# A change to a kernel

A Trainium2 kernel in raw Bass. Each change is traced through the code before it is run; then its result is given, and at the end why.

## The inputs

From the reference program:

~~~python
kernel_name = 'mk_gnn_ffn_d1_gnn_r32_94fe14'
~~~

The reference program's inputs, by name, type and shape:

~~~text
x: float32 [625, 512]
src: int32 [20000]
dst: int32 [20000]
L0_gnn_W: float32 [512, 512]
L0_gnn_b_w: float32 [512]
L0_gnn_a: float32 [1024]
L0_gnn_b_a: float32 []
L0_ffn_Wr: float32 [512, 8]
L0_ffn_br: float32 [8]
L0_ffn_W1: float32 [8, 512, 512]
L0_ffn_b1: float32 [8, 512]
L0_ffn_W2: float32 [8, 512, 512]
L0_ffn_b2: float32 [8, 512]
~~~

## The kernel

This version passes the check below. Parts that the changes do not touch are left out, as marked.

~~~python
from contextlib import ExitStack
import concourse.bass as bass
from concourse import mybir
F32 = mybir.dt.float32
BF16 = mybir.dt.bfloat16
F32R = mybir.dt.float32r
I32 = mybir.dt.int32
U32 = mybir.dt.uint32
ALU = mybir.AluOpType
ACT = mybir.ActivationFunctionType
AX_X = mybir.AxisListType.X
N = 625
D = 512
E = 20000
NE = 8
NB = 5
BP = N // NB
KB = D // 128
EPS = 1e-5
SLOPE = 0.2
MAX_W = 3e38
MIN_DEN = 1e-38
CH = 125
# ... lines 24 to 44 stand in the diff
RB = 8
XW = 112
RING = RB * BAT
OHW = SW + WC
CAP = 128
ROUNDS = -(-N // CAP)
# ... lines 51 to 63 stand in the diff
NO_TOKEN = 1 << 20
SPLIT_FROM = 0
# ... lines 66 to 73 stand in the diff
        offset = {}
        def sb(name, shape, dt=F32):
            offset[name] = -(-nc.sbuf_base // 32) * 32
            return ctx.enter_context(nc.sbuf_tensor(name, shape, dt))
        def over(host, skip, name, shape):
            return nc.alloc_sbuf_tensor_at(name, shape, F32R, offset=offset[host] + 4 * skip)
        def sem(name):
            return ctx.enter_context(nc.semaphore(name))
        rows = sb("rows", [BP, NB, ROW])
        xn = sb("xn", [BP, NB, D])
        xnT = sb("xnT", [128, KB, N])
        hx = sb("hx", [BP, NB, HXW])
        wexp_xsT = sb("wexp_xsT", [128, NB * NP])
        wexp = wexp_xsT[0:BP, :].rearrange("p (k n) -> p k n", k=NB)
        wt_fill = sb("wt_fill", [128, NB * NP])
        fill = wt_fill[:, 0:ROW]
        wt = wt_fill[0:BP, :].rearrange("p (k n) -> p k n", k=NB)
        diag_tile = sb("diag_tile", [BP, N])
        diag = diag_tile[:, 0:N].rearrange("p (k n) -> p k n", k=NB)
        sd_all = diag_tile[:, 0:N]
        sd_low = sb("sd_low", [BP, N])
        wg = sb("wg", [128, KB, HXW])
# ... lines 96 to 106 stand in the diff
        b1T = sb("b1T", [128, NE * KB])
        col_rows = sb("col_rows", [3 * KB, 128])
        cols = sb("cols", [128, 3 * KB])
        a_dst, a_src, b_col = (cols[:, i * KB:(i + 1) * KB] for i in range(3))
        wr_rows = wt_fill[0:KB, 1024:1024 + 128 * NE]
        w1_sb = sb("w1_sb", [128, WBUF, KB, D])
        w2_sb = sb("w2_sb", [128, WBUF, KB, D])
# ... lines 114 to 132 left out
        key_d = sb("key_d", [128, 2, NCH, 2], BF16)
        outside_k = sb("outside_k", [128, 2, NCH], BF16)
        shift = sb("shift", [128, NCH])
        iota_b = sb("iota_b", [128, 128], BF16)
        iota_g = sb("iota_g", [128, GW])
        gen_b = edge_gen[:, 0:GW // 2].bitcast(BF16)
        gen_a = edge_gen[:, GW // 2:GW // 2 + SW // 2].bitcast(BF16)
        ones_f = sb("ones_f", [128, 128])
        ones_b = sb("ones_b", [128, 128], BF16)
# ... lines 142 to 149 stand in the diff
        rstd1 = sb("rstd1", [BP, NB])
        vare = sb("vare", [BP, 2, NB])
        std1 = sb("std1", [BP, NB])
        base_l = sb("base_l", [BP, NB, NE])
# ... lines 154 to 174 left out
        xs_dram = nc.dram_tensor("xs_dram", [NE * CAP, ROW], F32, kind="Internal").ap()
        pairs = [ctx.enter_context(nc.psum_tensor(f"pair{i}", [128, 2, 512], F32)) for i in range(4)]
        pb = [pairs[i // 2][:, i % 2, :] for i in range(8)]
# ... lines 178 to 189 stand in the diff
        sdst_last = pb[7][:, 0:BP]
        count_bank = [pb[4], pb[5], pb[0], pb[1], pb[2], pb[3], pb[4]]
        gen_bank = pb[4]
        agg_pair = [pairs[3], pairs[0]]
        rank_bank = pb[4]
        over_sum = pb[3][0:1, 64:65]
        xsT_bank = [pb[2], pb[1]]
        near_bank = [pb[2], pb[5]]
        l1_bank = [(pb[3], pb[4]), (pb[5], pb[6])]
        l2_bank = [pb[7], pb[0]]
        x_loaded = [sem(f"x_loaded{b}") for b in range(NB)]
# ... lines 201 to 206 stand in the diff
        bias_loaded = sem("bias_loaded")
        ba_loaded = sem("ba_loaded")
        br_loaded = sem("br_loaded")
# ... lines 210 to 215 left out
        consts_made = sem("consts_made")
# ... lines 217 to 219 left out
        keys_copied = sem("keys_copied")
        src_paired = sem("src_paired")
        key_d_made = sem("key_d_made")
        bad_made = sem("bad_made")
# ... lines 224 to 228 left out
        xnT_ready = sem("xnT_ready")
# ... lines 230 to 236 left out
        b1_copied = sem("b1_copied")
        wr_centred = sem("wr_centred")
        cols_turned = sem("cols_turned")
        cols_copied = sem("cols_copied")
        w_turned = sem("w_turned")
# ... lines 242 to 255 stand in the diff
        base_scaled = sem("base_scaled")
        minus_br_made = sem("minus_br_made")
        x2_ready = sem("x2_ready")
# ... lines 259 to 265 left out
        h_done = sem("h_done")
        h_copied = sem("h_copied")
# ... lines 268 to 303 left out
        y_ready = sem("y_ready")
        out_written = sem("out_written")
        block = ctx.enter_context(nc.Block())
# ... lines 307 to 313 stand in the diff
        def _(sp):
            def load_x(b):
                sp.dma_start(rows[0:XW, b, 0:D], x[b * BP:b * BP + XW, :]).then_inc(x_loaded[b], 16)
            sp.dma_start(edge_i[:, 0, :, :], src.rearrange("(p h c) -> p h c", h=2, c=CH)).then_inc(edges_loaded, 16)
            sp.dma_start(rows[XW:BP, :, 0:D],
                         x.rearrange("(b p) n -> p b n", p=BP)[XW:BP, :, :]).then_inc(x_tail_loaded, 16)
            load_x(0)
            load_x(1)
            for k in range(2):
                sp.dma_start(wg[:, 2 * k:2 * k + 2, H0:H0 + D],
# ... lines 324 to 329 stand in the diff
            sp.dma_start(xs_dram.rearrange("(e p) r -> p e r", p=CAP),
                         fill[:, :].unsqueeze(1).to_broadcast([128, NE, ROW])).then_inc(fill_stored, 16)
            def load_weights(r, e):
                n = r * NE + e
                if not (isinstance(n, int) and n < WBUF):
                    sp.wait_ge(l2_done, n - WBUF + 1)
                sp.dma_start(w1_sb[:, e % WBUF, :, :],
                             w1[e].rearrange("(k p) f -> p k f", p=128)).then_inc(w_loaded[e], 16)
                sp.dma_start(w2_sb[:, e % WBUF, :, :],
                             w2[e].rearrange("(k p) f -> p k f", p=128)).then_inc(w_loaded[e], 16)
            def load_slots(r):
                sp.wait_ge(rows_scattered, (r + 1) * (16 * NB))
                for e in (2, 0, 3, 1, *range(4, NE)):
                    sp.dma_start(xs[:, e, :], xs_dram[e * CAP:(e + 1) * CAP, :]).then_inc(xs_loaded[e], 16)
            for e in range(WBUF):
                load_weights(0, e)
            sp.wait_ge(wt_done, NG)
            sp.dma_start(b2_bc, b2.partition_broadcast(128)).then_inc(b2_loaded, 16)
# ... lines 348 to 350 left out
            sp.wait_ge(over_flag, 1)
            more = sp.value_load(flags[0:1, 1:2])
            with sp.If(more != 0):
                with sp.Fori(1, ROUNDS) as r:
                    for e in range(WBUF):
                        load_weights(r, e)
                    sp.wait_ge(out_written, r * (16 * NE))
# ... lines 358 to 361 left out
        def _(pool):
            chain = [0]
            def link(ins):
                chain[0] += 1
                ins.then_inc(pool_chain, 1)
                pool.wait_ge(pool_chain, chain[0])
            nc.gpsimd.memset(ones_f[:, :], 1.0).then_inc(ones_made, 1)
            link(nc.gpsimd.memset(ident[:, :], 0.0))
            nc.gpsimd.affine_select(out=ident[:, :], in_=ident[:, :], compare_op=ALU.not_equal, fill=1.0,
# ... lines 371 to 414 stand in the diff
            for b in range(2, NB):
                inv_std(b)
            nc.gpsimd.memset(zeros_b[:, :], 0.0)
            nc.gpsimd.memset(ones_b[:, :], 1.0).then_inc(consts_made, 1)
            pool.wait_ge(wx_copied, 1)
            nc.gpsimd.memset(wexp[:, :, N:NP], 0.0).then_inc(consts_made, 1)
            pool.wait_ge(br_loaded, 16)
# ... lines 422 to 428 stand in the diff
                           allow_small_or_imprecise_dtypes=True)
            nc.gpsimd.iota(iota_g[:, :], pattern=[[1, GW]], base=0, channel_multiplier=0,
                           allow_small_or_imprecise_dtypes=True)
            link(nc.gpsimd.memset(lower[:, :], 1.0))
            nc.gpsimd.affine_select(out=lower[:, :], in_=lower[:, :], compare_op=ALU.is_gt, fill=0.0,
                                    base=0, pattern=[[1, BP]], channel_multiplier=-1).then_inc(consts_made, 1)
            def inv_std2(b):
                pool.wait_ge(var_ready, NB + b + 1)
                link(nc.gpsimd.tensor_tensor(rows[:, b, RSTD:RSTD + 1], vare[:, 1, b:b + 1], minus_half[:, :], ALU.pow))
                pool.sem_inc(rstd_ready, 1)
                nc.gpsimd.tensor_scalar(shift1[:, 1, b:b + 1], rows[:, b, MEAN:MEAN + 1], rows[:, b, RSTD:RSTD + 1],
                                        -1.0, ALU.mult, ALU.mult).then_inc(shift_ready, 1)
            slot_bound = pool.to_reg(NE * CAP - 1)
            token_bound = pool.to_reg(N - 1)
            def scatter_rows(r, b):
                pool.wait_ge(slots_ready, r * NB + b + 1)
                pool.sem_inc(pool_gate, 1)
# ... lines 446 to 449 left out
            def scatter_out(r):
                for e in range(NE):
                    pool.wait_ge(y_ready, r * NE + e + 1)
                    pool.sem_inc(pool_gate, 1)
# ... lines 454 to 475 left out
        def _(act):
            act.dma_start(edge_i[:, 1, :, :], dst.rearrange("(p h c) -> p h c", h=2, c=CH)).then_inc(edges_loaded, 16)
            act.dma_start(wr_rows[:, :], w_r.rearrange("(k p) e -> k (p e)", p=128)).then_inc(wr_loaded, 16)
            act.dma_start(col_rows[0:2 * KB, :], a.rearrange("(k p) -> k p", p=128)).then_inc(cols_loaded, 16)
            act.dma_start(col_rows[2 * KB:3 * KB, :], b_w.rearrange("(k p) -> k p", p=128)).then_inc(cols_loaded, 16)
            act.wait_ge(ones_made, 1)
            nc.scalar.activation(warm[:, :], ones_f[0:BP, 0:1], ACT.Exp)
            def normalise_block(b):
                act.wait_ge(rstd_ready, b + 1)
                nc.scalar.activation(xn[:, b, :], rows[:, b, 0:D], ACT.Identity, bias=shift1[:, 0, b:b + 1],
                                     scale=rstd1[:, b:b + 1]).then_inc(xn_ready, 1)
            def copy_xnT(b):
                act.wait_ge(xn_turned, b + 1)
                nc.scalar.copy(xnT[:, :, b * BP:(b + 1) * BP],
                               turn_bank[b % 2][:, 0:KB * BP].rearrange("p (k n) -> p k n", k=KB)).then_inc(xnT_ready, 1)
# ... lines 491 to 502 stand in the diff
                for i in range(2):
# ... lines 504 to 516 stand in the diff
            act.wait_ge(keys_copied, 1)
            nc.scalar.copy(key_d[0:CH, 0, :, :], keyT[0:CH, 0, :].unsqueeze(2).to_broadcast([CH, NCH, 2])).then_inc(src_paired, 1)
            act.wait_ge(cols_turned, 1)
            nc.scalar.copy(cols[:, :], cols_ps).then_inc(cols_copied, 1)
            act.wait_ge(wr_turned, 1)
            nc.scalar.copy(wr_sb[:, :, :], wrT_ps.rearrange("p (e k) -> p k e", e=NE)).then_inc(wr_copied, 1)
            normalise_block(0)
# ... lines 524 to 555 stand in the diff
                nc.scalar.activation(diag[:, k, :], ident[0:BP, 0:BP], ACT.Copy,
                                     scale=hx[:, k, SD:SD + 1]).then_inc(diag_ready, 1)
            def exp_leaky(k):
                act.wait_ge(leaky_made, k + 1)
                nc.scalar.activation(wexp[:, k, 0:N], wexp[:, k, 0:N], ACT.Exp,
                                     bias=hx[:, k, SS_LOW:SS_LOW + 1]).then_inc(wexp_ready, 1)
            act.wait_ge(sdst_done, 1)
# ... lines 563 to 574 stand in the diff
                if e < 2:
                    act.wait_ge(h_done, 2 * NB)
                else:
                    act.wait_ge(l2_done, e - 1)
                nc.scalar.copy(w2_hi[e % 2][:, :, :], w2_sb[:, e % WBUF, :, :]).then_inc(w2_hi_made, 1)
            high_w2(0)
            high_w2(1)
            def normalise_row(b):
                act.wait_ge(shift_ready, b + 1)
                nc.scalar.activation(xn[:, b, :], rows[:, b, 0:D], ACT.Identity, bias=shift1[:, 1, b:b + 1],
                                     scale=rows[:, b, RSTD:RSTD + 1]).then_inc(xn2_ready, 1)
            def gate(b):
                act.wait_ge(lmin_ready, b + 1)
                nc.scalar.activation(gate_e[:, b, :], lg[:, b, :], ACT.Exp, bias=lmin[:, b:b + 1], scale=-1.0,
                                     accum_out=gsum[:, b:b + 1]).then_inc(gates_exp, 1)
# ... lines 590 to 615 left out
            def relu(r, e):
# ... lines 617 to 619 left out
                for f in range(2):
                    last = nc.scalar.activation(h1T[:, e % 2, f, :], l1_bank[e % 2][0][:, f * CAP:(f + 1) * CAP], ACT.Relu,
                                                bias=b1T[:, e * KB + f:e * KB + f + 1])
                    if isinstance(r, int) and e in SPLIT:
                        last = nc.scalar.activation(h1_hi[:, e % 2, f, :], l1_bank[e % 2][0][:, f * CAP:(f + 1) * CAP],
                                                    ACT.Relu, bias=b1T[:, e * KB + f:e * KB + f + 1])
                last.then_inc(relu_act, 1)
# ... lines 627 to 633 left out
        def _(dve):
            chain = [0]
            def link(ins):
                chain[0] += 1
                ins.then_inc(dve_chain, 1)
                dve.wait_ge(dve_chain, chain[0])
            def make_keys():
                dve.wait_ge(edges_loaded, 2 * 16)
                link(nc.vector.tensor_copy(edge_f[:, :, :, :], edge_i[:, :, :, :]))
                srcf, dstf, hi = edge_f[:, 0, :, :], edge_f[:, 1, :, :], hi_f[:, :, :]
                link(nc.vector.tensor_scalar(hi, srcf, float(BP // 2), 1.0 / BP, ALU.subtract, ALU.mult))
                link(nc.vector.tensor_scalar(hi, hi, ROUND, ROUND, ALU.add, ALU.subtract))
                nc.vector.scalar_tensor_tensor(key_f[:, 0, :, :], hi, -float(BP), srcf, ALU.mult, ALU.add)
                nc.vector.scalar_tensor_tensor(key_f[:, 1, :, :], dstf, float(NB), hi, ALU.mult,
                                               ALU.add).then_inc(keys_made, 1)
            def block_stats(b):
                dve.wait_ge(x_loaded[b], 16)
# ... lines 651 to 662 stand in the diff
            block_stats(1)
            dve.wait_ge(keys_copied, 1)
            dve.wait_ge(consts_made, BANDS)
            nc.vector.tensor_tensor(key_d[0:CH, 1, :, :], keyT[0:CH, 1, :].unsqueeze(2).to_broadcast([CH, NCH, 2]),
                                    shift[0:CH, :].unsqueeze(2).to_broadcast([CH, NCH, 2]),
                                    ALU.subtract).then_inc(key_d_made, 1)
            dve.wait_ge(key_d_made, 1)
            dve.wait_ge(src_paired, 1)
            def onehots(q):
                n = min(BAT, NCH - q * BAT)
# ... lines 673 to 683 stand in the diff
                at = bass.ds(g * GN, GN)
                dve.wait_ge(*ready)
                nc.vector.scalar_tensor_tensor(wt[:, :, at], wexp[:, :, at], MAX_W,
                                               ps[0:BP, 0:GW].rearrange("p (n k) -> p k n", k=NB),
                                               ALU.min, ALU.mult).then_inc(done, 1)
            def weigh_band(g):
                weigh(g, (counts_done, g + 1), count_bank[g], wt_done)
            def leaky(k):
# ... lines 692 to 707 stand in the diff
                for k in LEAKY_AT.get(q, ()):
                    leaky(k)
                for g in WEIGH.get(q, ()):
                    if g == 0:
                        dve.wait_ge(consts_made, PADDING)
# ... lines 713 to 715 left out
            for g in range(WEIGHED, NG):
# ... lines 717 to 719 left out
            with dve.If(outside != 0):
                dve.wait_ge(wt_done, NG)
                dve.wait_ge(consts_made, ORDER)
                dve.sem_inc(gen_used, 1)
                dve.sem_inc(gen_wt, 1)
                with dve.Fori(0, NG) as g:
                    with dve.Fori(0, NCH) as c:
                        dve.wait_ge(gen_used, g * NCH + c + 1)
# ... lines 728 to 731 left out
                    nc.vector.tensor_scalar(keyT[0:CH, 1, :], keyT[0:CH, 1, :], -float(GW), None, ALU.add).then_inc(gen_wt, 1)
# ... lines 733 to 737 left out
            def add_gnn(b):
# ... lines 739 to 748 left out
                else:
                    dve.wait_ge(agg_half, 1)
                    invert_den(b)
                    for t in range(2):
# ... lines 753 to 755 left out
                        ins = nc.vector.scalar_tensor_tensor(half, pair[0:BP, t, AGG0:AGG0 + HALF], rden, half, ALU.mult, ALU.add)
# ... lines 757 to 896 left out
        def _(pe):
            def keep_busy(n, bank):
                for _ in range(n):
                    nc.tensor.matmul(bank[:, 0:128], ones_f[:, :], ones_f[:, :], start=True, stop=True,
                                     skip_group_check=True)
# ... lines 902 to 904 left out
            def turn_keys():
                pe.wait_ge(keys_made, 1)
                for s in range(2):
                    for h in range(2):
                        at = s * NCH + h * EP
                        last = nc.tensor.transpose(key_bank[0:CH, at:at + EP], key_f[:, s, h, :], ident[0:EP, 0:EP])
                last.then_inc(keys_turned, 1)
            def turn_x(b):
                pe.wait_ge(xn_ready, b + 1)
                if b >= 2:
                    pe.wait_ge(xnT_ready, b - 1)
                for k in range(KB):
                    last = nc.tensor.transpose(turn_bank[b % 2][:, k * BP:(k + 1) * BP], xn[:, b, k * 128:(k + 1) * 128],
                                               ident[0:BP, 0:BP])
                last.then_inc(xn_turned, 1)
            def turn_columns():
                pe.wait_ge(cols_loaded, 2 * 16)
                nc.tensor.transpose(cols_ps, col_rows[:, :], ident[0:3 * KB, 0:3 * KB]).then_inc(cols_turned, 1)
            def turn_wr():
                pe.wait_ge(wr_loaded, 16)
                for e in range(NE):
                    last = nc.tensor.transpose(wrT_ps[:, e * KB:(e + 1) * KB],
                                               wr_rows[:, :].rearrange("k (p e) -> k e p", e=NE)[:, e, :], ident[0:KB, 0:KB])
                last.then_inc(wr_turned, 1)
            def sum_wr():
                pe.wait_ge(wr_copied, 1)
                for k in range(KB):
                    last = nc.tensor.matmul(wr_ps, ones_f[:, :], wr_sb[:, k, :], start=(k == 0), stop=(k == KB - 1),
                                            skip_group_check=True)
                last.then_inc(wr_summed, 1)
            def turn_b1():
                pe.wait_ge(b1_loaded, 16)
                pe.wait_ge(w_turn_copied, KB)
                nc.tensor.transpose(b1_ps, b1_rows[:, :], ident[0:NE * KB, 0:NE * KB]).then_inc(b1_turned, 1)
            def turn_w(j):
                for k in range(2):
                    pe.wait_ge(wg_loaded[k], 16)
                if j >= 2:
                    pe.wait_ge(w_turn_copied, j - 1)
                for k in range(KB):
# ... lines 945 to 1025 stand in the diff
                elif g == 1:
                    pe.wait_ge(wx_copied, 1)
                elif g == 2:
                    pe.wait_ge(bad_flag, 1)
                elif g < NG - 1:
                    pe.wait_ge(h_copied, len(HALVES))
                elif g == NG - 1:
                    pe.wait_ge(wt_done, 1)
            opened = set()
            def count(c):
# ... lines 1036 to 1044 stand in the diff
                    if g not in opened:
                        opens_bank(g)
                    ins = nc.tensor.matmul(count_bank[g][0:SW, c0 - g * GW:c1 - g * GW], ring[0:CH, s, 0:SW],
                                           ring[0:CH, s, SW + c0 - lo:SW + c1 - lo], start=g not in opened, stop=False,
                                           skip_group_check=True)
                    opened.add(g)
                    if g == g0 and after > g0:
                        ins.then_inc(counts_done, 1)
                        if g1 == g0 and c % BAT == BAT - 1:
                            pe.sem_inc(onehots_free, 1)
                    elif g == g1 and c % BAT == BAT - 1:
                        ins.then_inc(onehots_free, 1)
            def aggregate(b, k):
                if k == 0:
                    pe.wait_ge(wt_done, min(-(-BP * (b + 1) // GN), NG))
                    if b == 0:
                        pe.wait_ge(h_copied, 2 * NB)
                        pe.wait_ge(sd_ready, 2)
                    elif b == 1:
                        pe.wait_ge(wt_done, 4)
                    else:
                        pe.wait_ge(raw_ready, b - 1)
                last = multiply(b, k)
                if k == NB - 1:
# ... lines 1069 to 1075 stand in the diff
                return multiply_half(b, k, 1)
            for c in range(NCH):
                count(c)
                if c % BAT == BAT - 1:
                    if c // BAT == SPREAD_AT:
# ... lines 1081 to 1086 stand in the diff
            pe.wait_ge(bad_flag, 1)
            outside = pe.value_load(flags[0:1, 0:1])
            with pe.If(outside != 0):
                pe.wait_ge(wt_done, NG)
                with pe.Fori(0, NG) as g:
                    pe.wait_ge(gen_wt, g * 2 + 1)
                    nc.tensor.matmul(gen_bank[:, :], zeros_b[:, 0:128], zeros_b[:, :], start=True, stop=False,
                                     skip_group_check=True)
                    with pe.Fori(0, NCH) as c:
                        pe.wait_ge(gen_made, g * NCH + c + 1)
                        nc.tensor.matmul(gen_bank[0:SW, 0:GW], gen_a[0:CH, :], gen_b[0:CH, :], start=False, stop=False,
                                         skip_group_check=True).then_inc(gen_used, 1)
                    nc.tensor.matmul(gen_bank[:, :], zeros_b[:, 0:128], zeros_b[:, :], start=False, stop=True,
                                     skip_group_check=True).then_inc(gen_counted, 1)
                pe.wait_ge(gen_wt, NG * 2 + 1)
# ... lines 1102 to 1121 left out
            for t in range(2):
                for k in range(NB):
                    if (t, k) == (0, 2):
                        order(NB - 3)
                    last = multiply_half(NB - 1, k, t)
# ... lines 1127 to 1232 left out
~~~

## The check

Each version is built for the chip and then run in the instruction-level simulator with its race detector on. The run must end, and the outputs must be finite and agree with the reference within bounds. A version can fail by a data race, a semaphore race, a deadlock, NaN or inf, wrong values, a read of memory that it has not written, or a refusal by the build. The simulator fills memory that was never written with NaN and refuses most reads of bytes that still belong to an earlier tile.

## Change 1, to the kernel above

~~~diff
--- before.py
+++ after.py
@@ -24,21 +24,23 @@
 NCH = E // CH
 EP = NCH // 2
 SW = BP + 1
-WC = 120
+WC = 114
+WINDOWS = [(14, 90)] * 2 + [(6, 106)] * 2 + [(2, 114)] * 8 + [(6, 106)] * 2 + [(14, 90)] * 2
+SAME_WINDOW = ((slice(0, 8, 7), 0), (slice(1, 7, 5), 2), (slice(2, 6), 4))
 GN = 100
 NG = -(-N // GN)
 NP = NG * GN
 GW = GN * NB
 BAT = 10
 NBAT = -(-NCH // BAT)
-PROJECT_AT = {0: ((1, 0),), 1: ((2, 0),), 2: ((3, 0),), 3: ((4, 0),), 4: ((2, 1),), 5: ((3, 1),), 6: ((4, 1),)}
+PROJECT_AT = {0: ((1, 0),), 1: ((2, 0),), 2: ((3, 0),), 3: ((4, 0),), 4: ((4, 1),)}
 SPREAD_AT = 4
 EARLY_AGG = (152,) * NB
-BUSY_START = 16
+BUSY_START = 13
 BEFORE_ORDER = 5
-BUSY_GAP = 6
-LATE_STATS = {1: 2, 2: 3, 3: 4}
-SMALL_AFTER = 8
+STATS_AT = {0: 2, 1: 3, 2: 4}
+EVICT_AT = {0: (0,), 1: (1,), 2: (2,), 6: (3,), 7: (4,), 8: (5,), 9: (6,), 10: (7,), 11: (8,), 13: (9,)}
+SMALL_AFTER = 9
 LEAKY_AT = {13: (0, 1), 14: (2, 3), 15: (4,)}
 WEIGH = {15: (0, 1, 2, 3, 4)}
 WEIGHED = sum(len(w) for w in WEIGH.values())
@@ -51,13 +53,12 @@
 ROW = D + 5
 GATE, TOK, MEAN, VAR, RSTD = D, D + 1, D + 2, D + 3, D + 4
 HALF = D // 2
-SD, SS_HIGH, SS_LOW, LOGIT, ONE, H0 = 0, 1, 2, 3, 3 + NE, 4 + NE
+BASE_L, SD, SS_HIGH, SS_LOW, LOGIT, ONE = 0, NE, NE + 1, NE + 2, NE + 3, 2 * NE + 3
+H0 = ONE + 1
 HW0 = H0 + HALF
-BASE_L = HW0 + HALF
-HXW = BASE_L + NE
+HXW = HW0 + HALF
 AGG0 = NE + 1
 NCAT = 3 + NE
-BIASP = 64
 FAR = 65536.0
 BASE = 4096.0
 ROUND = 1.5 * 2.0 ** 23
@@ -66,8 +67,8 @@
 NEAR = 2
 WBUF = 4
 def window_start(c):
-    return c // 32 * (32 * CH * N * NB // E) + c % 32 // 8 * 156 + c % 8 * 20 - 52
-IDENTITY, BANDS, SELECT, ONES_B, PADDING, ORDER = range(1, 7)
+    return c // 32 * (32 * CH * N * NB // E) + c % 32 // 8 * 156 + c % 8 // 2 * 39 + c % 2 * 20 - 48
+IDENTITY, BANDS, ONES_B, PADDING, ORDER = range(1, 6)
 def gnn_ffn(nc, x, src, dst, w_gnn, b_w, a, b_a, w_r, b_r, w1, b1, w2, b2, out):
     ctx = ExitStack()
     with ctx:
@@ -96,11 +97,10 @@
         w_turn = wexp_xsT[:, 0:KB * D].rearrange("p (j n) -> p j n", j=KB)
         cat = sb("cat", [128, KB, NCAT])
         cat_b = sb("cat_b", [128, KB, 2 + NE])
-        ba_bc = sb("ba_bc", [BIASP, 1])
-        ba_part = sb("ba_part", [BIASP, 2])
-        bias = wt_fill[0:BIASP, 2 * 1024 + 128:2 * 1024 + 128 + HXW]
-        bias_r = sb("bias_r", [BIASP, HXW], F32R)
-        select = sb("select", [BIASP, BP], F32R)
+        ba_bc = sb("ba_bc", [BP, 1])
+        ba_part = sb("ba_part", [BP, 2])
+        bias = wt_fill[0:BP, 2 * 1024 + 128:2 * 1024 + 128 + HXW]
+        wxT = wt_fill[0:NCAT, 2 * 1024 + 128 + HXW:2 * 1024 + 128 + HXW + D]
         wr_sb = sb("wr_sb", [128, KB, NE])
         br_bc = sb("br_bc", [BP, NE])
         b1_rows = wt_fill[0:NE * KB, 2 * 1024:2 * 1024 + 128]
@@ -142,8 +142,8 @@
         zeros_b = sb("zeros_b", [128, 512], BF16)
         ident = sb("ident", [128, 128])
         lower = sb("lower", [BP, BP], BF16)
-        bad = sb("bad", [128, 2])
-        bad_limit = sb("bad_limit", [128, 1])
+        bad = sb("bad", [128, 6])
+        bad_limit = sb("bad_limit", [128, 6])
         flags = sb("flags", [1, 2], I32)
         stats = sb("stats", [BP, 2, 6])
         mv = sb("mv", [BP, NB, 2])
@@ -178,12 +178,13 @@
         turn_bank = [pb[6], pb[7]]
         key_bank = pb[5]
         cols_ps = pb[4][:, 0:3 * KB]
-        wrT_ps = pb[4][:, 16:16 + KB * NE]
+        wrT_ps = pb[3][:, 0:KB * NE]
         b1_ps = pb[4][:, 64:64 + NE * KB]
         wr_ps = pb[0][:, 0:NE]
-        const_ps = pb[0][0:BIASP, 16:16 + 2 + NE]
+        const_ps = pb[0][0:BP, 16:16 + 2 + NE]
+        wxT_ps = pb[5][0:NCAT, :]
         w_turn_bank = [pb[3], pb[4]]
-        wx_ps = pb[5][:, 2 * NCH:2 * NCH + KB * NCAT]
+        wx_ps = pb[0][:, 32:32 + KB * NCAT]
         bad_sum = pb[0][0:1, 100:101]
         h_bank = [pb[1], pb[2], pb[3]]
         sdst_bank = pb[6]
@@ -201,6 +202,8 @@
         x_tail_loaded = sem("x_tail_loaded")
         edges_loaded = sem("edges_loaded")
         bias_zeroed = sem("bias_zeroed")
+        wxT_done = sem("wxT_done")
+        wxT_copied = sem("wxT_copied")
         wg_loaded = [sem(f"wg_loaded{k}") for k in range(2)]
         wr_loaded = sem("wr_loaded")
         cols_loaded = sem("cols_loaded")
@@ -242,14 +245,11 @@
         w_turn_copied = sem("w_turn_copied")
         cat_made = sem("cat_made")
         cat_b_made = sem("cat_b_made")
-        base_in_w = sem("base_in_w")
         wx_done = sem("wx_done")
         wx_copied = sem("wx_copied")
         consts_summed = sem("consts_summed")
         ba_parts_made = sem("ba_parts_made")
         bias_made = sem("bias_made")
-        bias_rounded = sem("bias_rounded")
-        bias_split = sem("bias_split")
         bad_summed = sem("bad_summed")
         sd_ready = sem("sd_ready")
         leaky_made = sem("leaky_made")
@@ -307,7 +307,7 @@
         def rows_of(t, b, w=D):
             return t[b * BP:(b + 1) * BP, 0:w]
         SPLIT = range(SPLIT_FROM, NE)
-        HALVES = [(0, 1), (1, 1), (0, 0)] + [at for q in sorted(PROJECT_AT) for at in PROJECT_AT[q]]
+        HALVES = [(0, 1), (1, 1), (2, 1), (3, 1), (0, 0)] + [at for q in sorted(PROJECT_AT) for at in PROJECT_AT[q]]
         def copies(b, t):
             return HALVES.index((b, t)) + 1
         @block.sync
@@ -324,6 +324,7 @@
                              w_gnn[k * 256:(k + 1) * 256, :].rearrange("(k p) n -> p k n", p=128)).then_inc(wg_loaded[k], 16)
             for b in range(2, NB):
                 load_x(b)
+            sp.dma_start(bias[:, H0:HXW], b_w.partition_broadcast(BP)).then_inc(bias_loaded, 16)
             sp.dma_start(br_bc[:, :], b_r.partition_broadcast(BP)).then_inc(br_loaded, 16)
             sp.dma_start(b1_rows[:, :], b1.rearrange("e (k p) -> (e k) p", p=128)).then_inc(b1_loaded, 16)
             sp.wait_ge(fill_made, 1)
@@ -371,44 +372,26 @@
                                     base=0, pattern=[[-1, 128]], channel_multiplier=1).then_inc(consts_made, 1)
             nc.gpsimd.iota(iota_b[:, :], pattern=[[1, 128]], base=0, channel_multiplier=0,
                            allow_small_or_imprecise_dtypes=True)
-            nc.gpsimd.iota(shift[:, :], pattern=[[window_start(32) - window_start(0), NCH // 32], [156, 4], [20, 8]],
+            nc.gpsimd.iota(shift[:, :], pattern=[[window_start(32) - window_start(0), NCH // 32], [156, 4], [39, 4], [20, 2]],
                            base=window_start(0), channel_multiplier=0,
                            allow_small_or_imprecise_dtypes=True).then_inc(consts_made, 1)
             link(nc.gpsimd.memset(minus_half[:, :], -0.5))
-            nc.gpsimd.memset(bad_limit[:, :], -float(WC - 1))
-            link(nc.gpsimd.memset(bias[:, :], 0.0))
+            for i, (at, q) in enumerate(SAME_WINDOW):
+                first, width = WINDOWS[q]
+                nc.gpsimd.memset(bad_limit[:, 2 * i:2 * i + 1], float(first))
+                nc.gpsimd.memset(bad_limit[:, 2 * i + 1:2 * i + 2], -float(first + width - 1))
+            link(nc.gpsimd.memset(bias[:, 0:ONE], 0.0))
             nc.gpsimd.memset(bias[:, ONE:ONE + 1], 1.0).then_inc(bias_zeroed, 1)
             nc.gpsimd.memset(wg[:, :, ONE:ONE + 1], 0.0)
             link(nc.gpsimd.memset(fill[:, :], 0.0))
             nc.gpsimd.memset(fill[:, TOK:TOK + 1].bitcast(I32), NO_TOKEN).then_inc(fill_made, 1)
-            link(nc.gpsimd.memset(select[:, :].bitcast(F32), 0.0))
-            link(nc.gpsimd.memset(select[0:1, :].bitcast(F32), 1.0))
-            nc.gpsimd.memset(select[32:33, :].bitcast(F32), 1.0).then_inc(consts_made, 1)
-            pool.wait_ge(consts_made, SELECT)
             def inv_std(b):
                 pool.wait_ge(var_ready, b + 1)
                 link(nc.gpsimd.tensor_tensor(rstd1[:, b:b + 1], vare[:, 0, b:b + 1], minus_half[:, :], ALU.pow))
                 nc.gpsimd.tensor_scalar(shift1[:, 0, b:b + 1], mv[:, b, 0:1], rstd1[:, b:b + 1], -1.0, ALU.mult,
                                         ALU.mult).then_inc(rstd_ready, 1)
-            def build_columns():
-                pool.wait_ge(cols_copied, 1)
-                nc.gpsimd.tensor_copy(cat[:, :, SD], a_dst)
-                nc.gpsimd.tensor_scalar(cat[:, :, SS_HIGH], a_src, 1.0 - SLOPE, None, ALU.mult)
-                nc.gpsimd.tensor_scalar(cat[:, :, SS_LOW], a_src, SLOPE, None, ALU.mult).then_inc(cat_made, 1)
-            def build_bias_columns():
-                link(nc.gpsimd.tensor_tensor(cat_b[:, :, 0], a_dst, a_src, ALU.add))
-                link(nc.gpsimd.tensor_tensor(cat_b[:, :, 1], cat_b[:, :, 0], b_col, ALU.mult))
-                nc.gpsimd.tensor_scalar(cat_b[:, :, 0], cat_b[:, :, 1], 1.0 - SLOPE, None, ALU.mult)
-                pool.wait_ge(wr_centred, 1)
-                nc.gpsimd.tensor_tensor(cat_b[:, :, 2:2 + NE], cat[:, :, LOGIT:LOGIT + NE],
-                                        b_col.unsqueeze(2).to_broadcast([128, KB, NE]), ALU.mult)
-                link(nc.gpsimd.tensor_copy(wg[:, :, BASE_L:HXW], cat[:, :, LOGIT:LOGIT + NE]))
-                pool.sem_inc(base_in_w, 1)
-                nc.gpsimd.tensor_scalar(cat_b[:, :, 1], cat_b[:, :, 1], SLOPE, None, ALU.mult).then_inc(cat_b_made, 1)
             inv_std(0)
             inv_std(1)
-            build_columns()
-            build_bias_columns()
             pool.wait_ge(ba_loaded, 16)
             nc.gpsimd.tensor_scalar(ba_part[:, 0:1], ba_bc[:, :], 1.0 - SLOPE, None, ALU.mult)
             nc.gpsimd.tensor_scalar(ba_part[:, 1:2], ba_bc[:, :], SLOPE, None, ALU.mult).then_inc(ba_parts_made, 1)
@@ -422,7 +405,7 @@
             nc.gpsimd.tensor_scalar(minus_br[:, :], br_bc[:, :], -1.0, None, ALU.mult).then_inc(minus_br_made, 1)
             link(nc.gpsimd.tensor_tensor(std1[:, :], vare[:, 0, :], rstd1[:, :], ALU.mult))
             pool.wait_ge(h_copied, 2 * NB)
-            nc.gpsimd.tensor_tensor(base_l[:, :, :], hx[:, :, BASE_L:HXW],
+            nc.gpsimd.tensor_tensor(base_l[:, :, :], hx[:, :, BASE_L:BASE_L + NE],
                                     std1[:, :].unsqueeze(2).to_broadcast([BP, NB, NE]), ALU.mult).then_inc(base_scaled, 1)
             nc.gpsimd.iota(rows[:, :, TOK:TOK + 1].bitcast(I32), pattern=[[BP, NB], [0, 1]], base=0, channel_multiplier=1)
             nc.gpsimd.iota(first_slot[:, :], pattern=[[CAP, NE]], base=-int(BASE), channel_multiplier=0,
@@ -491,12 +474,7 @@
             def copy_w_turn(j):
                 act.wait_ge(w_turned, j + 1)
                 nc.scalar.copy(w_turn[:, j, :], w_turn_bank[j % 2][:, :]).then_inc(w_turn_copied, 1)
-            def copy_h(i):
-                b, t = HALVES[i]
-                act.wait_ge(h_done, i + 1)
-                at = slice(0, HW0) if t == 0 else slice(HW0, HXW)
-                nc.scalar.copy(hx[:, b, at], h_bank[i % 3][0:BP, 0:at.stop - at.start]).then_inc(h_copied, 1)
-            def split_bias():
+            def fill_bias():
                 act.wait_ge(consts_summed, 1)
                 act.wait_ge(bias_zeroed, 1)
                 act.wait_ge(ba_parts_made, 1)
@@ -504,13 +482,10 @@
                     nc.scalar.activation(bias[:, SS_HIGH + i:SS_HIGH + i + 1], const_ps[:, i:i + 1], ACT.Identity,
                                          bias=ba_part[:, i:i + 1])
                 nc.scalar.copy(bias[:, LOGIT:LOGIT + NE], const_ps[:, 2:2 + NE]).then_inc(bias_made, 1)
-                act.wait_ge(bias_made, 1)
-                act.wait_ge(bias_loaded, 32)
-                nc.scalar.copy(bias_r[:, :], bias[:, :]).then_inc(bias_rounded, 1)
-            act.wait_ge(bias_zeroed, 1)
-            for i in range(2):
-                act.dma_start(bias[32 * i:32 * i + 1, H0:H0 + D], b_w.unsqueeze(0)).then_inc(bias_loaded, 16)
-            act.dma_start(ba_bc[:, :], b_a.partition_broadcast(BIASP)).then_inc(ba_loaded, 16)
+            def copy_wx():
+                act.wait_ge(wxT_done, 1)
+                nc.scalar.copy(wxT[:, :], wxT_ps).then_inc(wxT_copied, 1)
+            act.dma_start(ba_bc[:, :], b_a.partition_broadcast(BP)).then_inc(ba_loaded, 16)
             act.wait_ge(keys_turned, 1)
             nc.scalar.copy(keyT[0:CH, :, :].rearrange("q s (p h) -> q s h p", h=2),
                            key_bank[0:CH, 0:2 * NCH].rearrange("q (s h p) -> q s h p", s=2, h=2)).then_inc(keys_copied, 1)
@@ -524,32 +499,29 @@
             normalise_block(1)
             copy_xnT(0)
             copy_xnT(1)
+            normalise_block(2)
             copy_w_turn(0)
             copy_w_turn(1)
-            split_bias()
+            copy_xnT(2)
             copy_w_turn(2)
             copy_w_turn(3)
-            normalise_block(2)
-            copy_h(0)
-            copy_h(1)
-            copy_xnT(2)
             normalise_block(3)
+            fill_bias()
+            copy_xnT(3)
+            normalise_block(4)
+            copy_wx()
+            act.wait_ge(key_d_made, 1)
+            for i, (at, q) in enumerate(SAME_WINDOW):
+                for t in range(2):
+                    rel = key_d[0:CH, 1, :, 0].rearrange("p (g c) -> p g c", g=8)[:, at, :]
+                    nc.scalar.activation(outside_k[0:CH, t, :].rearrange("p (g c) -> p g c", g=8)[:, at, :], rel, ACT.Relu,
+                                         bias=bad_limit[0:CH, 2 * i + t:2 * i + t + 1], scale=1.0 if t else -1.0,
+                                         accum_out=bad[0:CH, 2 * i + t:2 * i + t + 1]).then_inc(bad_made, 1)
             act.wait_ge(wx_done, 1)
-            nc.scalar.copy(wg[:, :, 0:NCAT], wx_ps.rearrange("p (k c) -> p k c", k=KB)).then_inc(wx_copied, 1)
-            copy_xnT(3)
-            act.wait_ge(key_d_made, 1)
-            for t in range(2):
-                nc.scalar.activation(outside_k[0:CH, t, :], key_d[0:CH, 1, :, 0], ACT.Relu,
-                                     bias=bad_limit[0:CH, :] if t else 0.0, scale=1.0 if t else -1.0,
-                                     accum_out=bad[0:CH, t:t + 1]).then_inc(bad_made, 1)
-            copy_h(2)
-            normalise_block(4)
+            nc.scalar.copy(wg[:, :, SD:SD + NCAT], wx_ps.rearrange("p (k c) -> p k c", k=KB)).then_inc(wx_copied, 1)
+            copy_xnT(4)
             act.wait_ge(b1_turned, 1)
             nc.scalar.copy(b1T[:, :], b1_ps).then_inc(b1_copied, 1)
-            copy_h(3)
-            copy_xnT(4)
-            for i in range(4, 7):
-                copy_h(i)
             act.wait_ge(consts_made, IDENTITY)
             for k in range(NB):
                 act.wait_ge(h_copied, copies(k, 0))
@@ -563,12 +535,7 @@
             for to, slope in ((sd_low, SLOPE), (sd_all, 1.0)):
                 nc.scalar.activation(to[:, 0:4 * BP], sdst_bank[0:BP, 0:4 * BP], ACT.Copy, scale=slope)
                 nc.scalar.activation(to[:, 4 * BP:N], sdst_last[0:BP, :], ACT.Copy, scale=slope).then_inc(sd_ready, 1)
-            copy_h(7)
-            exp_leaky(0)
-            copy_h(8)
-            exp_leaky(1)
-            copy_h(9)
-            for k in range(2, NB):
+            for k in range(NB):
                 exp_leaky(k)
             def high_w2(e):
                 act.wait_ge(w_loaded[e], 32)
@@ -651,12 +618,23 @@
                 link(nc.vector.bn_stats(stats[:, b % 2, :], rows[:, b, 0:D]))
                 link(nc.vector.bn_aggr(mv[:, b, :], stats[:, b % 2, :]))
                 nc.vector.tensor_scalar(vare[:, 0, b:b + 1], mv[:, b, 1:2], EPS, None, ALU.add).then_inc(var_ready, 1)
-            def centre_wr():
+            def build_columns():
+                dve.wait_ge(cols_copied, 1)
+                nc.vector.tensor_copy(cat[:, :, 0], a_dst)
+                nc.vector.tensor_scalar(cat[:, :, 1], a_src, 1.0 - SLOPE, None, ALU.mult)
+                nc.vector.tensor_scalar(cat[:, :, 2], a_src, SLOPE, None, ALU.mult).then_inc(cat_made, 1)
+                link(nc.vector.tensor_tensor(cat_b[:, :, 0], a_dst, a_src, ALU.add))
                 dve.wait_ge(wr_summed, 1)
                 dve.wait_ge(wr_copied, 1)
-                nc.vector.scalar_tensor_tensor(cat[:, :, LOGIT:LOGIT + NE],
-                                               wr_ps.unsqueeze(1).to_broadcast([128, KB, NE]), 1.0 / D, wr_sb[:, :, :],
-                                               ALU.mult, ALU.subtract).then_inc(wr_centred, 1)
+                nc.vector.scalar_tensor_tensor(cat[:, :, 3:NCAT], wr_ps.unsqueeze(1).to_broadcast([128, KB, NE]), 1.0 / D,
+                                               wr_sb[:, :, :], ALU.mult, ALU.subtract).then_inc(wr_centred, 1)
+                link(nc.vector.tensor_tensor(cat_b[:, :, 1], cat_b[:, :, 0], b_col, ALU.mult))
+                nc.vector.tensor_scalar(cat_b[:, :, 0], cat_b[:, :, 1], 1.0 - SLOPE, None, ALU.mult)
+                dve.wait_ge(wr_centred, 1)
+                nc.vector.tensor_tensor(cat_b[:, :, 2:2 + NE], cat[:, :, 3:NCAT],
+                                        b_col.unsqueeze(2).to_broadcast([128, KB, NE]), ALU.mult)
+                link(nc.vector.tensor_copy(wg[:, :, BASE_L:BASE_L + NE], cat[:, :, 3:NCAT]))
+                nc.vector.tensor_scalar(cat_b[:, :, 1], cat_b[:, :, 1], SLOPE, None, ALU.mult).then_inc(cat_b_made, 1)
             make_keys()
             dve.wait_ge(x_tail_loaded, 16)
             block_stats(0)
@@ -673,11 +651,12 @@
                 if q >= RB:
                     dve.wait_ge(onehots_free, q - RB + 1)
                 to = ring[0:CH, (q % RB) * BAT:(q % RB) * BAT + n, :]
-                for s, c0, w in ((0, 0, SW), (1, SW, WC)):
+                first, width = WINDOWS[q]
+                for s, c0, w, i0 in ((0, 0, SW, 0), (1, SW, width, first)):
                     shape = [CH, n, w // 2, 2]
                     ins = nc.vector.tensor_tensor(
                         to[:, :, c0:c0 + w].rearrange("p c (w t) -> p c w t", t=2),
-                        iota_b[0:CH, 0:w].rearrange("p (w t) -> p w t", t=2).unsqueeze(1).to_broadcast(shape),
+                        iota_b[0:CH, i0:i0 + w].rearrange("p (w t) -> p w t", t=2).unsqueeze(1).to_broadcast(shape),
                         key_d[0:CH, s, q * BAT:q * BAT + n, :].unsqueeze(2).to_broadcast(shape), ALU.is_equal)
                 ins.then_inc(onehots_made, 1)
             def weigh(g, ready, ps, done):
@@ -692,16 +671,24 @@
                 dve.wait_ge(sd_ready, 2)
                 nc.vector.scalar_tensor_tensor(wexp[:, k, 0:N], sd_all, hx[:, k, SS_HIGH:SS_HIGH + 1], sd_low[:, :],
                                                ALU.add, ALU.max).then_inc(leaky_made, 1)
+            def evict_h(i):
+                b, t = HALVES[i]
+                at = slice(HW0, HXW) if t else slice(0, HW0)
+                dve.wait_ge(h_done, i + 1)
+                if i == 0:
+                    dve.wait_ge(bias_loaded, 16)
+                elif i == 4:
+                    dve.wait_ge(bias_made, 1)
+                nc.vector.tensor_tensor(hx[:, b, at], h_bank[i % 3][0:BP, 0:at.stop - at.start], bias[:, at],
+                                        ALU.add).then_inc(h_copied, 1)
             for q in range(NBAT):
                 onehots(q)
+                if q in STATS_AT:
+                    block_stats(STATS_AT[q])
                 if q == 0:
-                    centre_wr()
-                if q in LATE_STATS:
-                    block_stats(LATE_STATS[q])
-                if q == 3:
-                    dve.wait_ge(bias_rounded, 1)
-                    nc.vector.tensor_tensor(bias_r[32:33, :], bias[32:33, :], bias_r[32:33, :].bitcast(F32),
-                                            ALU.subtract).then_inc(bias_split, 1)
+                    build_columns()
+                for i in EVICT_AT.get(q, ()):
+                    evict_h(i)
                 if q == SMALL_AFTER:
                     dve.wait_ge(bad_summed, 1)
                     nc.vector.tensor_copy(flags[0:1, 0:1], bad_sum).then_inc(bad_flag, 1)
@@ -945,81 +932,78 @@
                     last = nc.tensor.transpose(w_turn_bank[j % 2][:, k * 128:(k + 1) * 128],
                                                wg[:, k, H0 + j * 128:H0 + (j + 1) * 128], ident[:, :])
                 last.then_inc(w_turned, 1)
-            def times_columns(ks):
+            def times_columns():
                 pe.wait_ge(w_turn_copied, KB)
                 pe.wait_ge(cat_made, 1)
                 pe.wait_ge(wr_centred, 1)
-                for k in ks:
-                    for j in range(KB):
-                        last = nc.tensor.matmul(wx_ps[:, k * NCAT:(k + 1) * NCAT], w_turn[:, j, k * 128:(k + 1) * 128],
-                                                cat[:, j, :], start=(j == 0), stop=(j == KB - 1), skip_group_check=True)
-                if KB - 1 in ks:
-                    last.then_inc(wx_done, 1)
+                pe.wait_ge(keys_copied, 1)
+                for j in range(KB):
+                    last = nc.tensor.matmul(wxT_ps, cat[:, j, :], w_turn[:, j, :], start=(j == 0), stop=(j == KB - 1))
+                last.then_inc(wxT_done, 1)
+            def turn_wx():
+                pe.wait_ge(wxT_copied, 1)
+                pe.wait_ge(bias_made, 1)
+                for k in range(KB):
+                    last = nc.tensor.transpose(wx_ps[:, k * NCAT:(k + 1) * NCAT], wxT[:, k * 128:(k + 1) * 128],
+                                               ident[0:NCAT, 0:NCAT])
+                last.then_inc(wx_done, 1)
             def sum_consts():
                 pe.wait_ge(cat_b_made, 1)
                 for j in range(KB):
-                    last = nc.tensor.matmul(const_ps, ones_f[:, 0:BIASP], cat_b[:, j, :], start=(j == 0),
+                    last = nc.tensor.matmul(const_ps, ones_f[:, 0:BP], cat_b[:, j, :], start=(j == 0),
                                             stop=(j == KB - 1), skip_group_check=True)
                 last.then_inc(consts_summed, 1)
-            def project(i, bias_later=False):
+            def project(i):
                 b, t = HALVES[i]
-                at = slice(0, HW0) if t == 0 else slice(HW0, HXW)
+                at = slice(HW0, HXW) if t else slice(0, HW0)
                 pe.wait_ge(xnT_ready, b + 1)
                 if i >= 3:
                     pe.wait_ge(h_copied, i - 2)
-                elif i == 0:
+                if i == 0:
                     for k in range(2):
                         pe.wait_ge(wg_loaded[k], 16)
-                    pe.wait_ge(base_in_w, 1)
                 elif t == 0:
                     pe.wait_ge(wx_copied, 1)
+                    pe.wait_ge(cat_b_made, 1)
                 for k in range(KB):
-                    nc.tensor.matmul(h_bank[i % 3][0:BP, 0:at.stop - at.start], xnT[:, k, b * BP:(b + 1) * BP], wg[:, k, at],
-                                     start=(k == 0), stop=False)
-                if not bias_later:
-                    add_bias(i)
-            def add_bias(i):
-                at = slice(0, HW0) if HALVES[i][1] == 0 else slice(HW0, HXW)
-                if i == 0:
-                    pe.wait_ge(bias_split, 1)
-                    pe.wait_ge(consts_made, SELECT)
-                nc.tensor.matmul(h_bank[i % 3][0:BP, 0:at.stop - at.start], select[:, :], bias_r[:, at], start=False,
-                                 stop=True).then_inc(h_done, 1)
+                    last = nc.tensor.matmul(h_bank[i % 3][0:BP, 0:at.stop - at.start], xnT[:, k, b * BP:(b + 1) * BP],
+                                            wg[:, k, at], start=(k == 0), stop=(k == KB - 1))
+                last.then_inc(h_done, 1)
+            def test_windows():
+                pe.wait_ge(bad_made, 6)
+                pe.wait_ge(wx_copied, 1)
+                for t in range(6):
+                    last = nc.tensor.matmul(bad_sum, ones_f[0:CH, 0:1], bad[0:CH, t:t + 1], start=(t == 0), stop=(t == 5),
+                                            skip_group_check=True)
+                last.then_inc(bad_summed, 1)
             def repeat_sdst():
                 for k in range(NB):
                     pe.wait_ge(diag_ready, k + 1)
                     to = sdst_bank[0:BP, k * BP:(k + 1) * BP] if k < 4 else sdst_last[0:BP, :]
                     last = nc.tensor.matmul(to, ones_f[0:BP, 0:BP], diag[:, k, :], start=True, stop=True)
                 last.then_inc(sdst_done, 1)
+            turn_keys()
             turn_columns()
             turn_wr()
-            turn_keys()
             sum_wr()
-            keep_busy(BUSY_GAP, pb[1])
             turn_x(0)
             turn_x(1)
-            project(0, bias_later=True)
+            project(0)
+            project(1)
             turn_w(0)
             turn_w(1)
-            project(1, bias_later=True)
-            sum_consts()
+            turn_x(2)
             turn_w(2)
             turn_w(3)
-            keep_busy(BUSY_GAP, pb[7])
-            add_bias(0)
-            add_bias(1)
-            times_columns((0, 1))
-            turn_x(2)
-            times_columns((2, 3))
+            project(2)
+            sum_consts()
             turn_x(3)
+            times_columns()
+            project(3)
+            turn_wx()
+            turn_x(4)
             turn_b1()
-            pe.wait_ge(bad_made, 2)
-            for t in range(2):
-                last = nc.tensor.matmul(bad_sum, ones_f[0:CH, 0:1], bad[0:CH, t:t + 1], start=(t == 0), stop=(t == 1),
-                                        skip_group_check=True)
-            last.then_inc(bad_summed, 1)
-            project(2)
-            turn_x(4)
+            project(4)
             def opens_bank(g):
                 if g == 0:
                     pe.wait_ge(b1_copied, 1)
@@ -1036,9 +1020,9 @@
                 s, q = c % RING, c // BAT
                 if c % BAT == 0:
                     pe.wait_ge(onehots_made, q + 1)
-                lo = window_start(c)
-                hi = lo + WC
-                after = NG if c == NCH - 1 else max(window_start(c + 1), 0) // GW
+                lo = window_start(c) + WINDOWS[q][0]
+                hi = lo + WINDOWS[q][1]
+                after = NG if c == NCH - 1 else max(window_start(c + 1) + WINDOWS[(c + 1) // BAT][0], 0) // GW
                 g0, g1 = max(lo, 0) // GW, min(hi - 1, N * NB - 1) // GW
                 for g in range(g0, g1 + 1):
                     c0, c1 = max(lo, g * GW, 0), min(hi, (g + 1) * GW, N * NB)
@@ -1069,7 +1053,7 @@
                     last.then_inc(agg_done, 1)
             def multiply_half(b, k, t):
                 to = agg_pair[b % 2][0:BP, 0, 0:AGG0 + HALF] if t == 0 else agg_pair[b % 2][0:BP, 1, AGG0:AGG0 + HALF]
-                at = slice(LOGIT, HW0) if t == 0 else slice(HW0, BASE_L)
+                at = slice(LOGIT, HW0) if t == 0 else slice(HW0, HXW)
                 return nc.tensor.matmul(to, wt[:, k, b * BP:(b + 1) * BP], hx[:, k, at], start=(k == 0), stop=(k == NB - 1))
             def multiply(b, k):
                 multiply_half(b, k, 0)
@@ -1081,6 +1065,8 @@
                         repeat_sdst()
                     for at in PROJECT_AT.get(c // BAT, ()):
                         project(HALVES.index(at))
+                    if c // BAT == 1:
+                        test_windows()
                 for i, at in enumerate(EARLY_AGG):
                     if at == c:
                         aggregate(i // NB, i % NB)
~~~

### Trace

1. Hunks in order.
 - Constants: `WC` becomes 114. `WINDOWS`, `SAME_WINDOW`, `STATS_AT` and `EVICT_AT` are new, and `PROJECT_AT` is shorter.
 - `hx` columns are re-laid: `BASE_L` 0, `SD` 8, `LOGIT` 11, `ONE` 19, `H0` 20, `HW0` 276, `HXW` 532.
 - `window_start` and the `shift` iota change together. `SELECT` leaves the `consts_made` list.
 - SBUF: `bias_r` and `select` go. `bias` spans `BP` rows, `wxT` is new in `wt_fill`, and `bad`/`bad_limit` get six columns.
 - PSUM: `wrT_ps` moves to pb[3], `wxT_ps` is new in pb[5], and `wx_ps` moves to pb[0].
 - Semaphores: `wxT_done` and `wxT_copied` are added; `base_in_w`, `bias_rounded` and `bias_split` are removed.
 - `HALVES` now starts (0,1),(1,1),(2,1),(3,1),(0,0).
 - SP loads `bias[:, H0:HXW]`. Pool loses `build_columns` and the select memsets.
 - ACT gains `fill_bias`, `copy_wx` and six window tests, and loses `copy_h`. DVE gains `build_columns` and `evict_h`.
 - PE: `times_columns` is rewritten, `turn_wx` and `test_windows` are new, `project` has no bias matmul, and the preamble order changes.
 - `count` uses per-batch windows, and `multiply_half` uses the new end column.

2. `consts_made`. Increments on Pool: ident 1, shift iota 2, `ones_b` 3, wexp padding 4, `lower` 5. The new range is IDENTITY 1, BANDS 2, ONES_B 3, PADDING 4, ORDER 5, so every value still names its producer.

3. Space in `wt_fill`: 5·700 = 3500 columns. `bias` is 2176..2708 and `wxT` is 2708..3220. `wr_rows` ends at 2048, `b1_rows` is 2048..2176, and `fill` is 0..517. Nothing overlaps. `wxT_ps` is 11 partitions by 512 fp32, exactly one bank.

4. Shift against `window_start`. The pattern [625,5],[156,4],[39,4],[20,2] with base -48 gives c=0: -48, c=1: -28, c=2: -9, c=31: 468+117+20-48 = 557. The Python formula gives the same values. `SAME_WINDOW` groups of 20 chunks are two batches: groups 0 and 7 use (14,90), 1 and 6 use (6,106), 2..5 use (2,114). This agrees with `WINDOWS`. Widths are even, so the pair rearrange divides.

5. Bank pb[0]. `wr_ps` is read by DVE before `cat_b_made`, which `sum_consts` waits for. `const_ps` is read by ACT before `bias_made`, which `turn_wx` waits for. `wx_ps` is read before `wx_copied`, and `test_windows` has `pe.wait_ge(wx_copied, 1)`. Count bank 2 waits for `bad_flag`. These accesses are ordered.

6. Bank pb[5]. `times_columns` waits for `keys_copied`. Count bank 1 waits for `wx_copied`, which ACT posts after its `wxT` copy. That order holds too.

7. Bank pb[3], with three users: `wrT_ps`, `w_turn_bank[0]`, and `h_bank[2]` (`h_bank = [pb[1], pb[2], pb[3]]`). Between `turn_wr` and `turn_w(0)`, PE has passed `pe.wait_ge(wr_copied, 1)` in `sum_wr`, so the first handover is good. `turn_w(2)` overwrites pb[3] after `pe.wait_ge(w_turn_copied, j - 1)` = 1, so the second is good as well.

8. Does anything hold `project(2)` until ACT has read what `turn_w(2)` left in pb[3]? PE order: `turn_x(2)`, `turn_w(2)`, `turn_w(3)`, `project(2)`. `turn_w(3)` waits for `w_turn_copied` ≥ 2, meaning copies 0 and 1 only. `project(2)` has (b,t) = (2,1) and i = 2. `pe.wait_ge(xnT_ready, b + 1)` waits for 3. `if i >= 3` is false, `if i == 0` is false, and `elif t == 0` is false. Its only wait is therefore `xnT_ready` ≥ 3.

9. ACT order: `copy_w_turn(0)`, `copy_w_turn(1)`, `copy_xnT(2)`, `copy_w_turn(2)`, `copy_w_turn(3)`. The third `xnT_ready` increment comes from `copy_xnT(2)`, which is ahead of `copy_w_turn(2)`. So `xnT_ready` = 3 does not show that the read of pb[3] has happened. `copy_w_turn(2)` cannot even start until `w_turned` ≥ 3, posted by the last transpose of `turn_w(2)`. After that, PE does four transposes into pb[4] and goes straight on to `nc.tensor.matmul(h_bank[2][0:BP, 0:256], ...)` with `start=True`. ACT meanwhile reads `w_turn_bank[0][:, :]`, all 128 partitions by 512 columns of pb[3].

10. Is there another chain? The first wait for `w_turn_copied` = `KB` is in `times_columns`, which follows `project(2)`. The old order had `times_columns((0, 1))` before `project(2)`, so that wait covered the bank; the move lost it. DVE and Pool supply nothing between the two points, since `project(2)` waits on neither. The Trainium skill's PSUM page says a TensorE write and a ScalarE read on the same bank and quadrant at once are a collision, and the chip does not arbitrate. Here even the same bytes are shared: partitions 0..124, columns 0..255.

11. Bank pb[4] in the same stretch: `turn_w(3)` is read by `copy_w_turn(3)`, and `turn_b1` waits for `w_turn_copied` ≥ `KB`, so that one is covered. Banks pb[1] and pb[2] under `project(0)` and `project(1)` are fresh. `project(3)` reuses pb[1] after `h_copied` ≥ 1.

12. Deadlock over evictions. Evictions 0, 1, 2 run at q = 0, 1, 2 and need only projects of the preamble. Evictions 3 and 4 at q = 6 and 7 need projects 3 and 4, also in the preamble. `onehots(8)` needs batch 0 counted. Eviction 5 at q 8 needs project 5, issued after batch 0, whose own wait is `h_copied` ≥ 3. Eviction 6 at q 9 needs project 6, after batch 1, with `h_copied` ≥ 4. `bad_flag` at q 9 needs `test_windows` after batch 1, and count bank 2 first opens at c = 48. `repeat_sdst` after batch 4 needs `h_copied` 9, given at q 11, which needs batch 3 and project 8. Count bank 3 opens at c = 74 and needs 10, given at q 13 after batch 5. No cycle is visible.

13. Preamble waits: `fill_bias` needs `consts_summed`, which follows `project(2)`. `project(2)` needs `copy_xnT(2)`, earlier on ACT. `normalise_block(4)` needs statistics made at q = 2 before eviction 2. All these run forward.

14. Bias reads. `evict_h(0)` waits for `bias_loaded` 16, matching the one DMA. `evict_h(4)` waits for `bias_made`, which ACT posts after `bias_zeroed`. `bad_limit` is written before `bias_zeroed` on Pool, behind the link, and ACT has waited for that.

15. Weighing. Values, space and semaphore counts come out consistent, and no cycle shows. The one certain fault is the unordered pair in pb[3]: the write of `project(2)` against the ACT read of `copy_w_turn(2)`. No printed semaphore separates them on any schedule, and they are issued close together. Wrong `wx` values could follow, but the race is met first. The forecast is a data race on a PSUM bank.

Verdict before the run: it fails with a data race (chance of passing: 4 in 100).

### Result

The version failed with a data race.

~~~text
PsumBankConflict: PSUM bank conflict (core 0): PE WRITE(pair1) and the earlier Activation READ(pair1) both use PSUM bank 3, partitions 0-31, and nothing orders them: the earlier instruction is Activation instruction #19 and engine PE is only synchronized with Activation instructions through #18.
Prior Instruction I-427 : ACT TensorCopy wait:S[w_turned]>=3 out=[dt.float32@wexp_xsT_set+1024:[[3500, 128], [1, 512]]] in=[dt.float32@pair1_set+512:[[1024, 128], [1, 512]]]  update:S[w_turn_copied]++1
Current Instruction I-1501 :  PE Matmult wait:S[xnT_ready]>=3 out=[dt.float32@pair1_set+512:[[1024, 125], [1, 256]]] in=[dt.float32@wg_set+276:[[2128, 128], [1, 256]], dt.float32@xnT_set+250:[[2500, 128], [1, 125]]] start_tensor_calc=True stop_tensor_calc=False tile_size=(128, 128) tile_position=(0, 0) 
~~~

## Trying a fix

Step 8 found this fault. I-1501 is the first matmul of `project(2)`, holding only `xnT_ready` >= 3; I-427, Activation #19, is `copy_w_turn(2)`, reading bank 3 after `w_turned` >= 3. Its completion makes `w_turn_copied` 3, the wait that `project(2)` lacks.

~~~diff
--- before.py
+++ after.py
@@ -960,4 +960,6 @@
                 if i >= 3:
                     pe.wait_ge(h_copied, i - 2)
+                elif i == 2:
+                    pe.wait_ge(w_turn_copied, 3)
                 if i == 0:
                     for k in range(2):
~~~

The third increment of `w_turn_copied` comes from `copy_w_turn(2)`, so its read of pb[3] ends before `project(2)` writes. ACT reaches that copy after `copy_xnT(2)`, and both need only PE work already issued, so the wait adds no cycle. The other preamble handovers, the column layout and the window arithmetic recount cleanly. The remaining risk is a second fault hidden by this early stop, perhaps in lines left out. Chance of passing: 85 in 100.

The patched version passed the check.

The pass confirms that the one added wait closes the reported pair and that no other fault shows in the simulator; it settles nothing about a chip. The patch cures the fault with no more order than needed. The forecast's "both need only PE work already issued" is too narrow: `copy_xnT(2)` also rests on `normalise_block(2)`, whose `rstd_ready` comes from Pool after DVE's `block_stats(2)`. `xnT_ready` already required that.

## Why change 1 failed

Two engines need ordering per PSUM bank and quadrant. The rule comes from the message and from the Trainium skill's page on PSUM. Before the change, `times_columns((0, 1))` stood ahead of `project(2)`, and its wait for `w_turn_copied` at `KB` protected bank 3. The accesses share bytes, so a chip could raise the collision or copy wrong weights (not run).

The trace in hindsight. The forecast was right. Steps 8 to 10 decided it, and the message confirms their pair, their `xnT_ready` wait of 3 and their shared columns. Step 7 is false in "with three users": pb[3] also serves `count_bank[5]`, `over_sum` and `l1_bank[0]`, though all of these come later than the faulty pair. Step 3 is false in "Nothing overlaps": it leaves out `wt`, which spans all 3500 columns of `wt_fill` on partitions 0 to 124 and so lies over `bias` and `wxT`. That does no harm, since `weigh` first writes `wt` at q = 15, behind a wait for `wexp_ready`, which ACT posts after waiting for the `leaky_made` that DVE posts behind its last read of `bias` at q = 13, and waits for `counts_done`, which PE posts after `turn_wx` has read `wxT`. The recounted figures of step 12 hold: count bank 2 opens at c = 48, since 889 + 2 + 114 = 1005, and bank 3 at c = 74, since 1397 + 2 + 114 = 1513. The failing run does not test for deadlock. The patched version keeps the same eviction schedule and ends, which supports step 12.

To carry over. When preamble work on TensorE is reordered or a PSUM bank is shared anew, check for each first write to the bank that a wait TensorE has passed covers the last reader of that bank, and not only an earlier instruction on that reader's queue.
